# A change to a kernel

A Trainium2 kernel in raw Bass. Each change is traced through the code before it is run; then its result is given, and at the end why.

## The inputs

From the reference program:

~~~python
kernel_name = 'mk_cond_resid_d2_seqx_r4_c720a4'
~~~

The reference program's inputs, by name, type and shape:

~~~text
x: float32 [8, 256, 256]
itok_B_0_7: int32 [8]
itok_B_0_15: int32 [8]
L0_cond_wi: float32 [1024, 256]
L0_cond_wo: float32 [256, 1024]
L0_cond_common_wi_a: float32 [16, 256]
L0_cond_common_wi_b: float32 [1024, 16]
L0_cond_common_wo_a: float32 [16, 1024]
L0_cond_common_wo_b: float32 [256, 16]
L0_cond_experts_wi_a: float32 [8, 16, 256]
L0_cond_experts_wi_b: float32 [8, 1024, 16]
L0_cond_experts_wo_a: float32 [8, 16, 1024]
L0_cond_experts_wo_b: float32 [8, 256, 16]
L1_cond_fc1_w: float32 [1024, 256]
L1_cond_fc1_b: float32 [1024]
L1_cond_fc2_w: float32 [192, 1024]
L1_cond_fc2_b: float32 [192]
L1_cond_experts_w: float32 [16, 64, 1024]
L1_cond_experts_b: float32 [16, 64]
~~~

## The kernel

This version passes the check below. Parts that the changes do not touch are left out, as marked.

~~~python
from contextlib import ExitStack
import concourse.bass as bass
from concourse import mybir
P = 128
B, T, D = 8, 256, 256
F = 1024
RANK = 32
PART = 64
SHARED = D - PART
ALPHA = 2.0
DC = D // P
FC = F // P
NJ = 4
FJ = FC // NJ
PAIRS = B // 2
T2 = 2 * T
FACW = F + D
K2 = 3 * RANK
F2W = D + P
RING = 4
WARM_UP = 9
def program(nc, x, a1_table, b1_table, f2_table, experts_in, wi, wo, fc1, fc2, bias1, bias2, idx, out):
    f32, f32r, i32 = mybir.dt.float32, mybir.dt.float32r, mybir.dt.int32
    ALU = mybir.AluOpType
    ACT = mybir.ActivationFunctionType
    with ExitStack() as ctx:
        def sb(name, shape, dt=f32):
            return ctx.enter_context(nc.sbuf_tensor(name, shape, dt))
        def pb(name):
            return ctx.enter_context(nc.psum_tensor(name, [P, 512], f32))
        def sem(name):
            return ctx.enter_context(nc.semaphore(name))
        def f(ap):
            return ap.bitcast(f32)
        idx_sb = sb("idx_sb", [1, 2 * B], i32)
        x_raw = sb("x_raw", [P, 2, DC, T2])
        raw = sb("raw", [P, FC * D])
# ... lines 38 to 44 left out
        x_hi, x_lo = (sb(f"x_{s}", [P, DC, T2], f32r) for s in ("hi", "lo"))
        wi_hi, wi_lo = (sb(f"wi_{s}", [P, NJ, DC * FJ * P], f32r) for s in ("hi", "lo"))
# ... lines 47 to 60 left out
        x1 = sb("x1", [P, 2, DC, T2])
        expert_bias = sb("expert_bias", [P, 2, 2])
        ps_w = pb("ps_w")
        ps_a = [pb("ps_a0"), pb("ps_a1")]
        ps_b = pb("ps_b")
        ps_c = [pb("ps_c0"), pb("ps_c1")]
        ps_d = [pb("ps_d0"), pb("ps_d1")]
        in_idx = sem("in_idx")
        in_x = [sem("in_x0"), sem("in_x1")]
        in_wi = [sem(f"in_wi{j}") for j in range(NJ)]
        in_wo = sem("in_wo")
        in_a1 = [sem("in_a1_even"), sem("in_a1_odd")]
        in_b1 = sem("in_b1")
# ... lines 74 to 79 left out
        out_stored = sem("out_stored")
        zeroed = sem("zeroed")
        low_done, fold_done = sem("low_done"), sem("fold_done")
        a_done, b_done, c_done, d_done = sem("a_done"), sem("b_done"), sem("c_done"), sem("d_done")
        x_rounded, x_ready = sem("x_rounded"), sem("x_ready")
        wi_rounded, wi_ready = sem("wi_rounded"), sem("wi_ready")
        a1_rounded, a1_ready = sem("a1_rounded"), sem("a1_ready")
        low_rounded, low_ready = sem("low_rounded"), sem("low_ready")
        b1_rounded, b1_ready = sem("b1_rounded"), sem("b1_ready")
        f2_rounded, f2_ready = sem("f2_rounded"), sem("f2_ready")
        w_summed, w_rounded, w_ready = sem("w_summed"), sem("w_rounded"), sem("w_ready")
        h_rounded, h_ready = sem("h_rounded"), sem("h_ready")
        x1_summed, x1_rounded, x1_ready = sem("x1_summed"), sem("x1_rounded"), sem("x1_ready")
        g_made, g_rounded, g_ready = sem("g_made"), sem("g_rounded"), sem("g_ready")
        fc1_rounded, fc1_ready = sem("fc1_rounded"), sem("fc1_ready")
        fc2_rounded, fc2_ready = sem("fc2_rounded"), sem("fc2_ready")
        expert_rounded, expert_ready = sem("expert_rounded"), sem("expert_ready")
        out_made = sem("out_made")
        expert_biased = sem("expert_biased")
        def a_bank(p, i):
            return ps_c[i - 2] if p == 0 and 2 <= i < 4 else ps_a[i % 2]
        def low_bank(p):
            return ps_b if p == 0 else ps_a[1]
        def g_slot(q, k):
            if q == PAIRS - 1 and k >= RING:
                return h_hi[:, k, :], h_lo[:, k, :]
            return g_hi[:, k % RING, :], g_lo[:, k % RING, :]
        def fc2_raw():
            return raw[:, 0:FC * SHARED].rearrange("p (k n) -> p k n", k=FC)
        def expert_raw_cols(v):
            at = v * (FC * PART + 1)
            return expert_raw[:, at:at + FC * PART].rearrange("p (k n) -> p k n", k=FC)
        def expert_cols(t, v):
            return t[:, :, (1 + v) * P + PART:(2 + v) * P]
        def fc1_raw(j):
            return raw[:, j * FJ * D:(j + 1) * FJ * D].rearrange("p (k n) -> p k n", k=FJ)
        block = ctx.enter_context(nc.Block())
        @block.sync
        def _(sp):
            def row0(b):
                return sp.value_load(idx_sb[0:1, b:b + 1], min_val=0, max_val=b1_table.shape[0] - 1)
            def row1(b):
                return sp.value_load(idx_sb[0:1, B + b:B + b + 1], min_val=0, max_val=experts_in.shape[0] - 1)
            def load_idx():
                sp.dma_start(idx_sb[:, :], idx).then_inc(in_idx, 16)
            def load_first_x(c):
                sp.dma_start(x_raw[:, 0, c, :], x[0, :, c * T2:(c + 1) * T2]).then_inc(in_x[c], 16)
            def load_wi(j):
                sp.dma_start(raw[:, j * FJ * D:(j + 1) * FJ * D], wi[:, j, :]).then_inc(in_wi[j], 16)
            def load_a1(p):
                if p == 0:
                    sp.wait_ge(in_idx, 16)
                if p >= 2:
                    sp.wait_ge(a1_ready, p - 1)
                for u in range(2):
                    row = row0(2 * p + u)
                    sp.dma_start(a1_raw[:, p % 2, u, :], a1_table[bass.ds(row, 1), :, :].rearrange("a p n -> (a p) n"))\
                        .then_inc(in_a1[p % 2], 16)
            def load_b1(b):
                if b >= 2:
                    sp.wait_ge(b1_ready, b if b > 2 else 1)
                row = row0(b)
                src = b1_table[bass.ds(row, 1), :, :].rearrange("a p n -> (a p) n")
                if b == 1:
                    sp.dma_start(expert_raw[:, 0:F], src).then_inc(in_b1_second, 16)
                else:
                    sp.dma_start(b1_raw[:, :], src).then_inc(in_b1, 16)
            def load_f2(b):
                if b:
                    sp.wait_ge(f2_ready, b)
                row = row0(b)
                sp.dma_start(f2_raw[0:K2, :], f2_table[bass.ds(row, 1), :, :].rearrange("a p n -> (a p) n"))\
                    .then_inc(in_f2, 16)
            def load_wo():
                sp.dma_start(wo_raw[:, :, :], wo).then_inc(in_wo, 16)
            def load_biases():
                sp.dma_start(bias1_sb[:, :], bias1).then_inc(in_bias, 16)
                sp.dma_start(bias2_sb[:, :], bias2).then_inc(in_bias, 16)
            def load_fc1():
                sp.wait_ge(wi_ready, NJ)
                sp.dma_start(raw[:, :], fc1).then_inc(in_fc1, 16)
            def load_fc2():
                sp.wait_ge(fc1_ready, NJ)
                sp.dma_start(raw[:, 0:FC * SHARED], fc2).then_inc(in_fc2, 16)
            def load_x(p):
                if p >= 2:
                    sp.wait_ge(x1_summed, 2 * p - 2)
                for c in range(DC):
                    sp.wait_ge(in_x[c], 16 * p)
                    sp.dma_start(x_raw[:, p % 2, c, :], x[p, :, c * T2:(c + 1) * T2]).then_inc(in_x[c], 16)
            def load_expert(q):
                if q:
                    sp.wait_ge(expert_ready, 2 * q)
                    sp.wait_ge(expert_biased, q)
                else:
                    sp.wait_ge(b1_ready, 2)
                for v in range(2):
                    row = row1(2 * q + v)
                    at = v * (FC * PART + 1)
                    sp.dma_start(expert_raw[:, at:at + FC * PART + 1],
                                 experts_in[bass.ds(row, 1), :, :].rearrange("a p n -> (a p) n"))\
                        .then_inc(in_expert, 16)
            def store(q, c):
                sp.wait_ge(out_made, DC * q + c + 1)
                sp.dma_start(out[q, :, c * T2:(c + 1) * T2], x1[:, q % 2, c, :]).then_inc(out_stored, 16)
            def store_last(v):
                q = PAIRS - 1
                sp.wait_ge(out_made, DC * q + 2 + v)
                at = T2 + v * T
                sp.dma_start(out[q, :, at:at + T], x1[:, q % 2, 1, v * T:(v + 1) * T]).then_inc(out_stored, 16)
            load_first_x(0)
            load_wi(0)
            load_first_x(1)
            load_wi(1)
            load_idx()
            load_a1(0)
            load_b1(0)
            load_b1(1)
# ... lines 198 to 223 left out
            store_last(1)
            sp.wait_ge(out_stored, 16 * (DC * PAIRS + 1))
        @block.tensor
        def _(pe):
            def products(acc, w, v, start, stop):
                pe.matmul(acc, w[0], v[0], start=start, stop=False, skip_group_check=True)
                pe.matmul(acc, w[0], v[1], start=False, stop=False, skip_group_check=True)
                return pe.matmul(acc, w[1], v[0], start=False, stop=stop, skip_group_check=True)
            def a_base(p, i):
                j, o = i // FJ, i % FJ
                if i >= 2 and p == 0:
                    if i >= 4:
                        pe.wait_ge(h_ready, i - 3 if i < 6 else i - 1)
                elif i >= 2 or p:
                    pe.wait_ge(h_ready, FC * p + i - 1)
                if i == 1 and p:
                    pe.wait_ge(low_ready, p + 1)
                if p == 0 and o == 0:
                    pe.wait_ge(wi_rounded, j + 1)
                for c in range(DC):
                    w = slice((c * FJ + o) * P, (c * FJ + o + 1) * P)
                    if i == 0:
                        pe.wait_ge(x_rounded, DC * p + c + 1)
                    pe.matmul(a_bank(p, i)[:, :], wi_hi[:, j, w], x_hi[:, c, :], start=c == 0, stop=False,
                              skip_group_check=True)
                    if i == 0:
                        pe.wait_ge(x_ready, DC * p + c + 1)
                    pe.matmul(a_bank(p, i)[:, :], wi_hi[:, j, w], x_lo[:, c, :], start=False, stop=False,
                              skip_group_check=True)
                    if p == 0 and o == 0 and c == 0:
                        pe.wait_ge(wi_ready, j + 1)
                    pe.matmul(a_bank(p, i)[:, :], wi_lo[:, j, w], x_hi[:, c, :], start=False, stop=False,
                              skip_group_check=True)
            def a_experts(p, i):
                if i == 0:
                    pe.wait_ge(low_ready, p + 1)
                for u in range(2):
                    if i == 0:
                        pe.wait_ge(b1_ready, 2 * p + u + 1)
                    t = slice(u * T, (u + 1) * T)
                    mm = pe.matmul(a_bank(p, i)[:, t], b1[:, u, i * P:(i + 1) * P], low[:, t], start=False,
                                   stop=u == 1, skip_group_check=True)
                mm.then_inc(a_done, 1)
            def unit_a(p, i):
                a_base(p, i)
                a_experts(p, i)
            def unit_low(p):
                pe.wait_ge(x_ready, DC * (p + 1))
                pe.wait_ge(a1_ready, p + 1)
                if p:
                    pe.wait_ge(h_ready, FC * p)
                for u in range(2):
                    t = slice(u * T, (u + 1) * T)
                    for c in range(DC):
                        pe.matmul(low_bank(p)[:, t], a1[:, u, c, :], x_hi[:, c, t], start=u == c == 0, stop=False,
                                  skip_group_check=True)
                        mm = pe.matmul(low_bank(p)[0:K2, t], a1[:, u, c, 0:K2], x_lo[:, c, t], start=False,
                                       stop=u == c == 1, skip_group_check=True)
                mm.then_inc(low_done, 1)
            def fold(b, j):
                if j == 0:
                    pe.wait_ge(f2_ready, b + 1)
                if b or j:
                    pe.wait_ge(w_summed, NJ * b + j)
                for o in range(FJ):
                    k = j * FJ + o
                    mm = pe.matmul(ps_w[:, o * D:(o + 1) * D], f2[0:K2, D + k * P:D + (k + 1) * P], f2[0:K2, 0:D],
                                   start=True, stop=True)
                mm.then_inc(fold_done, 1)
            def unit_b(b, j):
                p, u = b // 2, b % 2
                if j == 0 and b:
                    pe.wait_ge(x1_summed, b)
                if j == 0 and b == 0:
                    pe.wait_ge(low_ready, 1)
                pe.wait_ge(w_ready, NJ * b + j + 1)
                if u == 0:
                    pe.wait_ge(h_ready, FC * p + FJ * (j + 1))
                for o in range(FJ):
                    k = j * FJ + o
                    v = slice(u * T, (u + 1) * T)
                    for c in range(DC):
                        w = slice(o * D + c * P, o * D + (c + 1) * P)
                        mm = products(ps_b[:, c * T:(c + 1) * T], (w2_hi[:, j, w], w2_lo[:, j, w]),
                                      (h_hi[:, k, v], h_lo[:, k, v]), k == c == 0, k == FC - 1)
                mm.then_inc(b_done, 1)
            def unit_c(q, k):
                if k == 0:
                    pe.wait_ge(x1_ready, 2 * q + 2)
                if q == 0 and k % FJ == 0:
                    pe.wait_ge(fc1_ready, k // FJ + 1)
                if k >= 2 or q:
                    pe.wait_ge(g_made, FC * q + k - 1)
                for c in range(DC):
                    w = slice(c * P, (c + 1) * P)
                    mm = products(ps_c[k % 2][:, :], (fc1_hi[:, k, w], fc1_lo[:, k, w]),
                                  (x1_hi[:, c, :], x1_lo[:, c, :]), c == 0, c == DC - 1)
                mm.then_inc(c_done, 1)
            def unit_d0(q, k):
                hi, lo = g_slot(q, k)
                pe.wait_ge(g_ready, FC * q + k + 1)
                if k == 0:
                    pe.wait_ge(fc2_ready, 2)
                    if q:
                        pe.wait_ge(out_made, DC * q - 1)
                products(ps_d[0][:, :], (fc2_hi[:, k, 0:P], fc2_lo[:, k, 0:P]), (hi, lo), k == 0, k == FC - 1)\
                    .then_inc(d_done, 1)
            def d1_products(q, k, v, acc, start):
                hi, lo = g_slot(q, k)
                t = slice(v * T, (v + 1) * T)
                w = slice((1 + v) * P, (2 + v) * P)
                return products(acc, (fc2_hi[:, k, w], fc2_lo[:, k, w]), (hi[:, t], lo[:, t]), start, k == FC - 1)
            def unit_d1(q, k):
                if k == 0:
                    pe.wait_ge(expert_ready, 2 * q + 2)
                    if q:
                        pe.wait_ge(out_made, DC * q)
                for v in range(2):
                    mm = d1_products(q, k, v, ps_d[1][:, v * T:(v + 1) * T], k == v == 0)
                mm.then_inc(d_done, 1)
            def unit_d(q, k):
                unit_d0(q, k)
                unit_d1(q, k)
            def warm_up():
                pe.wait_ge(zeroed, 1)
                moving = zero[:, :].unsqueeze(1).broadcast_to([P, 4, P])
                for _ in range(WARM_UP):
                    pe.matmul(ps_a[1][:, :], zero[:, :], moving, start=True, stop=True)
            def unit_d1_last(v):
                q = PAIRS - 1
                acc = (ps_d[1], ps_w)[v][:, 0:T]
                if v == 0:
                    pe.wait_ge(expert_ready, 2 * q + 2)
                    pe.wait_ge(out_made, DC * q)
                for k in range(FC):
                    mm = d1_products(q, k, v, acc, k == 0)
                mm.then_inc(d_done, 1)
            warm_up()
            a_base(0, 0)
            a_base(0, 1)
            unit_low(0)
            a_base(0, 2)
            a_base(0, 3)
            for i in range(4):
                a_experts(0, i)
            unit_a(0, 4)
            unit_a(0, 5)
            fold(0, 0)
            unit_a(0, 6)
            fold(0, 1)
            unit_a(0, 7)
            for p in range(PAIRS):
                b = 2 * p
                q = p - 1
                if p:
                    unit_a(p, 0)
                    unit_a(p, 1)
                    unit_c(q, 0)
                    unit_a(p, 2)
                    fold(b, 0)
                    unit_c(q, 1)
                    unit_a(p, 3)
                    fold(b, 1)
                    unit_c(q, 2)
                    unit_a(p, 4)
                    fold(b, 2)
                    unit_c(q, 3)
                    unit_a(p, 5)
                    fold(b, 3)
                    unit_d(q, 0)
                    unit_c(q, 4)
                    unit_a(p, 6)
                    unit_d(q, 1)
                    unit_c(q, 5)
                    unit_a(p, 7)
                    unit_d(q, 2)
                    unit_c(q, 6)
                    unit_d(q, 3)
                    unit_c(q, 7)
                hold = p == PAIRS - 1
                for j in range(NJ):
# ... lines 405 to 407 left out
                    if j:
                        fold(b + 1, j - 1)
                    if p and not (hold and j >= 2):
                        unit_d(q, 4 + j)
                for j in range(NJ):
                    unit_b(b + 1, j)
                    if j == 0:
                        fold(b + 1, NJ - 1)
                    if j == 2 and p + 1 < PAIRS:
                        unit_low(p + 1)
            q = PAIRS - 1
            unit_d(q - 1, 6)
            unit_d(q - 1, 7)
            for k in range(FC):
                unit_c(q, k)
            for k in range(FC):
# ... lines 424 to 427 left out
        def _(act):
            def round_x(p, c):
                act.wait_ge(in_x[c], 16 * (p + 1))
                if p and c == 0:
                    act.wait_ge(a_done, FC * p)
                act.activation(x_hi[:, c, :], x_raw[:, p % 2, c, :], ACT.Copy).then_inc(x_rounded, 1)
            def round_wi(j):
                act.wait_ge(in_wi[j], 16)
                act.activation(wi_hi[:, j, :], raw[:, j * FJ * D:(j + 1) * FJ * D], ACT.Copy).then_inc(wi_rounded, 1)
            def round_a1(p):
                act.wait_ge(in_a1[p % 2], 32 * (p // 2 + 1))
                if p:
                    act.wait_ge(low_done, p)
                src = a1_raw[:, p % 2, :, :].rearrange("p u (c r) -> p (u c) r", c=DC)
                dst = a1[:, :, :, 0:K2].rearrange("p u c (g r) -> p (u c) g r", g=3)
                act.activation(dst, src.unsqueeze(2).broadcast_to([P, 2 * DC, 3, RANK]), ACT.Copy)\
                    .then_inc(a1_rounded, 1)
            def round_low(p):
                act.wait_ge(low_done, p + 1)
                act.activation(low[:, :], low_bank(p)[:, :], ACT.Copy, scale=ALPHA).then_inc(low_rounded, 1)
            def round_b1(b):
                u = b % 2
                if b == 1:
                    act.wait_ge(in_b1_second, 16)
                else:
                    act.wait_ge(in_b1, 16 * max(b, 1))
                if b >= 2:
                    act.wait_ge(a_done, FC * (b // 2))
                src = expert_raw[:, 0:F] if b == 1 else b1_raw[:, :]
                act.activation(b1[:, u, :], src, ACT.Copy).then_inc(b1_rounded, 1)
            def round_f2(b):
                act.wait_ge(in_f2, 16 * (b + 1))
                if b:
                    act.wait_ge(fold_done, NJ * b)
                act.activation(f2[0:K2, :], f2_raw[0:K2, :], ACT.Copy).then_inc(f2_rounded, 1)
            def round_w(b, j):
                n = NJ * b + j
                act.wait_ge(w_summed, n + 1)
                if b:
                    act.wait_ge(b_done, n - NJ + 1)
                act.activation(w2_hi[:, j, :], w_sum[:, n % 2, :], ACT.Copy).then_inc(w_rounded, 1)
            def relu(p, i):
                act.wait_ge(a_done, FC * p + i + 1)
                if p and i == 0:
                    act.wait_ge(b_done, 2 * NJ * p)
                act.activation(h_hi[:, i, :], a_bank(p, i)[:, :], ACT.Relu).then_inc(h_rounded, 1)
            def gelu(q, k):
                n = FC * q + k
                act.wait_ge(c_done, n + 1)
                if n == 0:
                    act.wait_ge(in_bias, 32)
                if n >= 2:
                    act.wait_ge(g_ready, n - 1)
                act.activation(g_full[:, k % 2, :], ps_c[k % 2][:, :], ACT.Gelu, bias=bias1_sb[:, k:k + 1])\
                    .then_inc(g_made, 1)
                act.wait_ge(g_made, n + 1)
                if q == PAIRS - 1 and k >= RING:
                    if k == RING:
                        act.wait_ge(b_done, 2 * NJ * PAIRS)
                elif n >= RING:
                    act.wait_ge(d_done, DC * (n - RING + 1))
                act.activation(g_slot(q, k)[0], g_full[:, k % 2, :], ACT.Copy).then_inc(g_rounded, 1)
            def round_x1(b):
                p, u = b // 2, b % 2
                act.wait_ge(x1_summed, b + 1)
                if p:
                    act.wait_ge(c_done, FC * p)
                t = slice(u * T, (u + 1) * T)
                act.activation(x1_hi[:, :, t], x1[:, p % 2, :, t], ACT.Copy).then_inc(x1_rounded, 1)
            def round_fc1(j):
                act.wait_ge(in_fc1, 16)
                act.activation(fc1_hi[:, j * FJ:(j + 1) * FJ, :], fc1_raw(j), ACT.Copy).then_inc(fc1_rounded, 1)
            def round_fc2(copy):
                act.wait_ge(in_fc2, 16)
                if copy:
                    act.activation(fc2_hi[:, :, D:D + PART], fc2_raw()[:, :, P:SHARED], ACT.Copy)\
                        .then_inc(fc2_rounded, 1)
                else:
                    act.activation(fc2_hi[:, :, 0:SHARED], fc2_raw(), ACT.Copy).then_inc(fc2_rounded, 1)
            def copy_expert_bias(q):
                act.wait_ge(in_expert, 32 * (q + 1))
                if q >= 2:
                    act.wait_ge(out_made, DC * (q - 1))
                bias = expert_raw[:, :].rearrange("p (v n) -> p v n", v=2)[:, :, FC * PART]
                act.activation(expert_bias[:, q % 2, :], bias, ACT.Copy).then_inc(expert_biased, 1)
            def round_expert(q):
                act.wait_ge(in_expert, 32 * (q + 1))
                if q:
                    act.wait_ge(d_done, DC * FC * q)
                for v in range(2):
                    act.activation(expert_cols(fc2_hi, v), expert_raw_cols(v), ACT.Copy).then_inc(expert_rounded, 1)
            def load_wi(j):
                act.dma_start(raw[:, j * FJ * D:(j + 1) * FJ * D], wi[:, j, :]).then_inc(in_wi[j], 16)
            def load_table():
                act.wait_ge(zeroed, 1)
                act.activation(scratch[:, :], zero[:, 0:1], ACT.Gelu)
            load_table()
            load_wi(2)
            load_wi(3)
            round_x(0, 0)
            round_wi(0)
            round_x(0, 1)
            round_wi(1)
            round_a1(0)
            round_wi(2)
            round_wi(3)
# ... lines 534 to 605 left out
        def _(dve):
            def lo_x(p, c):
                dve.wait_ge(x_rounded, DC * p + c + 1)
                dve.tensor_tensor(x_lo[:, c, :], x_raw[:, p % 2, c, :], f(x_hi[:, c, :]), ALU.subtract)\
                    .then_inc(x_ready, 1)
            def lo_wi(j):
                dve.wait_ge(wi_rounded, j + 1)
                dve.tensor_tensor(wi_lo[:, j, :], raw[:, j * FJ * D:(j + 1) * FJ * D], f(wi_hi[:, j, :]),
                                  ALU.subtract).then_inc(wi_ready, 1)
            def lo_a1(p):
                dve.wait_ge(a1_rounded, p + 1)
                src = a1_raw[:, p % 2, :, :].rearrange("p u (c r) -> p u c r", c=DC)
                dve.tensor_tensor(a1[:, :, :, K2:P], src, f(a1[:, :, :, 0:RANK]), ALU.subtract).then_inc(a1_ready, 1)
            def lo_low(p):
                dve.wait_ge(low_rounded, p + 1)
                rows = slice(RANK, 2 * RANK)
                dve.scalar_tensor_tensor(out=low[rows, :], in0=low_bank(p)[rows, :], scalar=ALPHA,
                                         in1=f(low[rows, :]), op0=ALU.mult, op1=ALU.subtract).then_inc(low_ready, 1)
            def lo_b1(b):
                u = b % 2
                dve.wait_ge(b1_rounded, b + 1)
                rows = slice(2 * RANK, 3 * RANK)
                src = expert_raw[rows, 0:F] if b == 1 else b1_raw[rows, :]
                dve.tensor_tensor(b1[rows, u, :], src, f(b1[rows, u, :]), ALU.subtract).then_inc(b1_ready, 1)
            def lo_f2(b):
                dve.wait_ge(f2_rounded, b + 1)
                rows = slice(RANK, 2 * RANK)
                dve.tensor_tensor(f2[rows, 0:D], f2_raw[rows, 0:D], f(f2[rows, 0:D]), ALU.subtract)
                rows = slice(2 * RANK, 3 * RANK)
                dve.tensor_tensor(f2[rows, D:FACW], f2_raw[rows, D:FACW], f(f2[rows, D:FACW]), ALU.subtract)\
                    .then_inc(f2_ready, 1)
            def sum_w(b, j):
                n = NJ * b + j
                dve.wait_ge(fold_done, n + 1)
                if n == 0:
                    dve.wait_ge(in_wo, 16)
                if n >= 2:
                    dve.wait_ge(w_ready, n - 1)
                dve.scalar_tensor_tensor(out=w_sum[:, n % 2, :], in0=ps_w[:, :], scalar=ALPHA, in1=wo_raw[:, j, :],
                                         op0=ALU.mult, op1=ALU.add).then_inc(w_summed, 1)
            def lo_w(b, j):
                n = NJ * b + j
                dve.wait_ge(w_rounded, n + 1)
                dve.tensor_tensor(w2_lo[:, j, :], w_sum[:, n % 2, :], f(w2_hi[:, j, :]), ALU.subtract)\
                    .then_inc(w_ready, 1)
            def lo_h(p, i):
                dve.wait_ge(h_rounded, FC * p + i + 1)
                dve.scalar_tensor_tensor(out=h_lo[:, i, :], in0=a_bank(p, i)[:, :], scalar=0.0, in1=f(h_hi[:, i, :]),
                                         op0=ALU.max, op1=ALU.subtract).then_inc(h_ready, 1)
            def lo_g(q, k):
                hi, lo = g_slot(q, k)
                dve.wait_ge(g_rounded, FC * q + k + 1)
                dve.tensor_tensor(lo, g_full[:, k % 2, :], f(hi), ALU.subtract).then_inc(g_ready, 1)
            def sum_x1(b):
                p, u = b // 2, b % 2
                dve.wait_ge(b_done, NJ * (b + 1))
                if p >= 2 and u == 0:
                    dve.wait_ge(out_stored, 16 * DC * (p - 1))
                t = slice(u * T, (u + 1) * T)
                dve.tensor_tensor(x1[:, p % 2, :, t], ps_b[:, :].rearrange("p (c t) -> p c t", c=DC),
                                  x_raw[:, p % 2, :, t], ALU.add).then_inc(x1_summed, 1)
            def lo_x1(b):
                p, u = b // 2, b % 2
                dve.wait_ge(x1_rounded, b + 1)
                t = slice(u * T, (u + 1) * T)
                dve.tensor_tensor(x1_lo[:, :, t], x1[:, p % 2, :, t], f(x1_hi[:, :, t]), ALU.subtract)\
                    .then_inc(x1_ready, 1)
            def lo_fc1(j):
                dve.wait_ge(fc1_rounded, j + 1)
                k = slice(j * FJ, (j + 1) * FJ)
                dve.tensor_tensor(fc1_lo[:, k, :], fc1_raw(j), f(fc1_hi[:, k, :]), ALU.subtract).then_inc(fc1_ready, 1)
            def lo_fc2():
                dve.wait_ge(fc2_rounded, 2)
                dve.tensor_tensor(fc2_lo[:, :, 0:SHARED], fc2_raw(), f(fc2_hi[:, :, 0:SHARED]), ALU.subtract)\
                    .then_inc(fc2_ready, 1)
                dve.tensor_tensor(fc2_lo[:, :, D:D + PART], fc2_raw()[:, :, P:SHARED], f(fc2_hi[:, :, D:D + PART]),
                                  ALU.subtract).then_inc(fc2_ready, 1)
            def lo_expert(q):
                for v in range(2):
                    dve.wait_ge(expert_rounded, 2 * q + 1 + v)
                    dve.tensor_tensor(expert_cols(fc2_lo, v), expert_raw_cols(v), f(expert_cols(fc2_hi, v)),
                                      ALU.subtract).then_inc(expert_ready, 1)
            def out_first(q):
                if q == 0:
                    dve.wait_ge(in_bias, 32)
                dve.wait_ge(d_done, DC * FC * (q + 1) - 1 if q < PAIRS - 1 else DC * FC * q + FC)
                dve.scalar_tensor_tensor(out=x1[:, q % 2, 0, :], in0=ps_d[0][:, :], scalar=bias2_sb[:, 0:1],
                                         in1=x1[:, q % 2, 0, :], op0=ALU.add, op1=ALU.add).then_inc(out_made, 1)
            def out_half(q, v, acc):
                t = slice(v * T, (v + 1) * T)
                return dve.scalar_tensor_tensor(out=x1[:, q % 2, 1, t], in0=acc, scalar=expert_bias[:, q % 2, v:v + 1],
                                                in1=x1[:, q % 2, 1, t], op0=ALU.add, op1=ALU.add)
            def out_second(q):
                dve.wait_ge(d_done, DC * FC * (q + 1))
                dve.wait_ge(expert_biased, q + 1)
                out_half(q, 0, ps_d[1][:, 0:T])
                out_half(q, 1, ps_d[1][:, T:T2]).then_inc(out_made, 1)
            def out_last(v):
                q = PAIRS - 1
                dve.wait_ge(d_done, DC * FC * q + FC + 1 + v)
                if v == 0:
                    dve.wait_ge(expert_biased, q + 1)
                out_half(q, v, (ps_d[1], ps_w)[v][:, 0:T]).then_inc(out_made, 1)
            def clear():
                dve.memset(zero[:, :], 0.0).then_inc(zeroed, 1)
            clear()
            lo_x(0, 0)
            lo_wi(0)
            lo_x(0, 1)
            lo_wi(1)
            lo_a1(0)
            lo_wi(2)
            lo_wi(3)
# ... lines 719 to 813 left out
def kernel(**inputs):
# ... lines 815 to 817 left out
    def get(name):
        return np.asarray(inputs[name])
    x = get("x").reshape(PAIRS, 2, T, DC, P).transpose(0, 4, 3, 1, 2).reshape(PAIRS, P, DC * T2)
    wi = get("L0_cond_wi").reshape(NJ, FJ * P, DC, P).transpose(3, 0, 2, 1).reshape(P, NJ, DC * FJ * P)
# ... lines 822 to 824 left out
    def with_common(common, expert):
        return np.concatenate([np.broadcast_to(common, expert.shape), expert], axis=1)
# ... lines 827 to 830 left out
    b1 = np.tile(b1, (1, P // RANK, 1))
    f2 = np.concatenate([with_common(get("L0_cond_common_wo_b").T, get("L0_cond_experts_wo_b").transpose(0, 2, 1)),
                         with_common(get("L0_cond_common_wo_a"), get("L0_cond_experts_wo_a"))], axis=2)
    f2 = np.tile(f2, (1, K2 // RANK, 1))
# ... lines 835 to 847 left out
    for name, a in arrays.items():
        a = np.ascontiguousarray(a)
        feeds[f"{name}_dram"] = a
        args.append(nc.dram_tensor(f"{name}_dram", a.shape, mybir.dt.from_np(a.dtype), kind="ExternalInput").ap())
    args.append(nc.dram_tensor("out_dram", (PAIRS, P, DC * T2), mybir.dt.float32, kind="ExternalOutput").ap())
# ... lines 853 to 857 left out
~~~

## The check

Each version is built for the chip and then run in the instruction-level simulator with its race detector on. The run must end, and the outputs must be finite and agree with the reference within bounds. A version can fail by a data race, a semaphore race, a deadlock, NaN or inf, wrong values, a read of memory that it has not written, or a refusal by the build. The simulator fills memory that was never written with NaN and refuses most reads of bytes that still belong to an earlier tile.

## Change 1, to the kernel above

~~~diff
--- before.py
+++ after.py
@@ -67,7 +67,8 @@
         ps_d = [pb("ps_d0"), pb("ps_d1")]
         in_idx = sem("in_idx")
         in_x = [sem("in_x0"), sem("in_x1")]
-        in_wi = [sem(f"in_wi{j}") for j in range(NJ)]
+        in_first_wi = [sem("in_first_wi0"), sem("in_first_wi1")]
+        in_wi = [sem(f"in_wi{j}") for j in range(1, NJ)]
         in_wo = sem("in_wo")
         in_a1 = [sem("in_a1_even"), sem("in_a1_odd")]
         in_b1 = sem("in_b1")
@@ -80,8 +81,10 @@
         out_stored = sem("out_stored")
         zeroed = sem("zeroed")
         low_done, fold_done = sem("low_done"), sem("fold_done")
-        a_done, b_done, c_done, d_done = sem("a_done"), sem("b_done"), sem("c_done"), sem("d_done")
+        a_done, b_done, c_done = sem("a_done"), sem("b_done"), sem("c_done")
+        d0_done, d1_done = sem("d0_done"), sem("d1_done")
         x_rounded, x_ready = sem("x_rounded"), sem("x_ready")
+        first_wi_rounded, first_wi_ready = sem("first_wi_rounded"), sem("first_wi_ready")
         wi_rounded, wi_ready = sem("wi_rounded"), sem("wi_ready")
         a1_rounded, a1_ready = sem("a1_rounded"), sem("a1_ready")
         low_rounded, low_ready = sem("low_rounded"), sem("low_ready")
@@ -94,10 +97,10 @@
         fc1_rounded, fc1_ready = sem("fc1_rounded"), sem("fc1_ready")
         fc2_rounded, fc2_ready = sem("fc2_rounded"), sem("fc2_ready")
         expert_rounded, expert_ready = sem("expert_rounded"), sem("expert_ready")
-        out_made = sem("out_made")
+        out_first_made, out_second_made = sem("out_first_made"), sem("out_second_made")
         expert_biased = sem("expert_biased")
         def a_bank(p, i):
-            return ps_c[i - 2] if p == 0 and 2 <= i < 4 else ps_a[i % 2]
+            return (ps_c + ps_d)[i - 2] if p == 0 and 2 <= i < 6 else ps_a[i % 2]
         def low_bank(p):
             return ps_b if p == 0 else ps_a[1]
         def g_slot(q, k):
@@ -111,6 +114,10 @@
             return expert_raw[:, at:at + FC * PART].rearrange("p (k n) -> p k n", k=FC)
         def expert_cols(t, v):
             return t[:, :, (1 + v) * P + PART:(2 + v) * P]
+        def first_wi(t, c):
+            return t[:, 0, c * FJ * P:(c + 1) * FJ * P]
+        def first_wi_raw(c):
+            return raw[:, c * FJ * P:(c + 1) * FJ * P]
         def fc1_raw(j):
             return raw[:, j * FJ * D:(j + 1) * FJ * D].rearrange("p (k n) -> p k n", k=FJ)
         block = ctx.enter_context(nc.Block())
@@ -120,23 +127,25 @@
                 return sp.value_load(idx_sb[0:1, b:b + 1], min_val=0, max_val=b1_table.shape[0] - 1)
             def row1(b):
                 return sp.value_load(idx_sb[0:1, B + b:B + b + 1], min_val=0, max_val=experts_in.shape[0] - 1)
-            def load_idx():
-                sp.dma_start(idx_sb[:, :], idx).then_inc(in_idx, 16)
             def load_first_x(c):
                 sp.dma_start(x_raw[:, 0, c, :], x[0, :, c * T2:(c + 1) * T2]).then_inc(in_x[c], 16)
+            def load_first_wi(c):
+                sp.dma_start(first_wi_raw(c), first_wi(wi, c)).then_inc(in_first_wi[c], 16)
             def load_wi(j):
-                sp.dma_start(raw[:, j * FJ * D:(j + 1) * FJ * D], wi[:, j, :]).then_inc(in_wi[j], 16)
+                sp.dma_start(raw[:, j * FJ * D:(j + 1) * FJ * D], wi[:, j, :]).then_inc(in_wi[j - 1], 16)
             def load_a1(p):
-                if p == 0:
+                if p < 2:
                     sp.wait_ge(in_idx, 16)
-                if p >= 2:
+                else:
                     sp.wait_ge(a1_ready, p - 1)
                 for u in range(2):
                     row = row0(2 * p + u)
                     sp.dma_start(a1_raw[:, p % 2, u, :], a1_table[bass.ds(row, 1), :, :].rearrange("a p n -> (a p) n"))\
                         .then_inc(in_a1[p % 2], 16)
             def load_b1(b):
-                if b >= 2:
+                if b < 2:
+                    sp.wait_ge(in_idx, 16)
+                else:
                     sp.wait_ge(b1_ready, b if b > 2 else 1)
                 row = row0(b)
                 src = b1_table[bass.ds(row, 1), :, :].rearrange("a p n -> (a p) n")
@@ -147,6 +156,8 @@
             def load_f2(b):
                 if b:
                     sp.wait_ge(f2_ready, b)
+                else:
+                    sp.wait_ge(in_idx, 16)
                 row = row0(b)
                 sp.dma_start(f2_raw[0:K2, :], f2_table[bass.ds(row, 1), :, :].rearrange("a p n -> (a p) n"))\
                     .then_inc(in_f2, 16)
@@ -156,7 +167,8 @@
                 sp.dma_start(bias1_sb[:, :], bias1).then_inc(in_bias, 16)
                 sp.dma_start(bias2_sb[:, :], bias2).then_inc(in_bias, 16)
             def load_fc1():
-                sp.wait_ge(wi_ready, NJ)
+                sp.wait_ge(first_wi_ready, DC)
+                sp.wait_ge(wi_ready, NJ - 1)
                 sp.dma_start(raw[:, :], fc1).then_inc(in_fc1, 16)
             def load_fc2():
                 sp.wait_ge(fc1_ready, NJ)
@@ -180,18 +192,18 @@
                                  experts_in[bass.ds(row, 1), :, :].rearrange("a p n -> (a p) n"))\
                         .then_inc(in_expert, 16)
             def store(q, c):
-                sp.wait_ge(out_made, DC * q + c + 1)
+                sp.wait_ge((out_first_made, out_second_made)[c], q + 1)
                 sp.dma_start(out[q, :, c * T2:(c + 1) * T2], x1[:, q % 2, c, :]).then_inc(out_stored, 16)
             def store_last(v):
                 q = PAIRS - 1
-                sp.wait_ge(out_made, DC * q + 2 + v)
+                sp.wait_ge(out_second_made, q + 1 + v)
                 at = T2 + v * T
                 sp.dma_start(out[q, :, at:at + T], x1[:, q % 2, 1, v * T:(v + 1) * T]).then_inc(out_stored, 16)
             load_first_x(0)
-            load_wi(0)
+            load_first_wi(0)
             load_first_x(1)
+            load_first_wi(1)
             load_wi(1)
-            load_idx()
             load_a1(0)
             load_b1(0)
             load_b1(1)
@@ -229,31 +241,37 @@
                 pe.matmul(acc, w[0], v[0], start=start, stop=False, skip_group_check=True)
                 pe.matmul(acc, w[0], v[1], start=False, stop=False, skip_group_check=True)
                 return pe.matmul(acc, w[1], v[0], start=False, stop=stop, skip_group_check=True)
+            def a_half(p, i, c):
+                j, o = i // FJ, i % FJ
+                if c == 0:
+                    if p == 0 and i >= 6:
+                        pe.wait_ge(h_ready, i - 5)
+                    elif p:
+                        pe.wait_ge(h_ready, FC * p + i - 1)
+                    if i == 1 and p:
+                        pe.wait_ge(low_ready, p + 1)
+                    if p == 0 and j and o == 0:
+                        pe.wait_ge(wi_rounded, j)
+                w = slice((c * FJ + o) * P, (c * FJ + o + 1) * P)
+                if i == 0:
+                    pe.wait_ge(x_rounded, DC * p + c + 1)
+                if p == i == 0:
+                    pe.wait_ge(first_wi_rounded, c + 1)
+                pe.matmul(a_bank(p, i)[:, :], wi_hi[:, j, w], x_hi[:, c, :], start=c == 0, stop=False,
+                          skip_group_check=True)
+                if i == 0:
+                    pe.wait_ge(x_ready, DC * p + c + 1)
+                pe.matmul(a_bank(p, i)[:, :], wi_hi[:, j, w], x_lo[:, c, :], start=False, stop=False,
+                          skip_group_check=True)
+                if p == i == 0:
+                    pe.wait_ge(first_wi_ready, c + 1)
+                if p == 0 and j and o == c == 0:
+                    pe.wait_ge(wi_ready, j)
+                pe.matmul(a_bank(p, i)[:, :], wi_lo[:, j, w], x_hi[:, c, :], start=False, stop=False,
+                          skip_group_check=True)
             def a_base(p, i):
-                j, o = i // FJ, i % FJ
-                if i >= 2 and p == 0:
-                    if i >= 4:
-                        pe.wait_ge(h_ready, i - 3 if i < 6 else i - 1)
-                elif i >= 2 or p:
-                    pe.wait_ge(h_ready, FC * p + i - 1)
-                if i == 1 and p:
-                    pe.wait_ge(low_ready, p + 1)
-                if p == 0 and o == 0:
-                    pe.wait_ge(wi_rounded, j + 1)
                 for c in range(DC):
-                    w = slice((c * FJ + o) * P, (c * FJ + o + 1) * P)
-                    if i == 0:
-                        pe.wait_ge(x_rounded, DC * p + c + 1)
-                    pe.matmul(a_bank(p, i)[:, :], wi_hi[:, j, w], x_hi[:, c, :], start=c == 0, stop=False,
-                              skip_group_check=True)
-                    if i == 0:
-                        pe.wait_ge(x_ready, DC * p + c + 1)
-                    pe.matmul(a_bank(p, i)[:, :], wi_hi[:, j, w], x_lo[:, c, :], start=False, stop=False,
-                              skip_group_check=True)
-                    if p == 0 and o == 0 and c == 0:
-                        pe.wait_ge(wi_ready, j + 1)
-                    pe.matmul(a_bank(p, i)[:, :], wi_lo[:, j, w], x_hi[:, c, :], start=False, stop=False,
-                              skip_group_check=True)
+                    a_half(p, i, c)
             def a_experts(p, i):
                 if i == 0:
                     pe.wait_ge(low_ready, p + 1)
@@ -264,9 +282,6 @@
                     mm = pe.matmul(a_bank(p, i)[:, t], b1[:, u, i * P:(i + 1) * P], low[:, t], start=False,
                                    stop=u == 1, skip_group_check=True)
                 mm.then_inc(a_done, 1)
-            def unit_a(p, i):
-                a_base(p, i)
-                a_experts(p, i)
             def unit_low(p):
                 pe.wait_ge(x_ready, DC * (p + 1))
                 pe.wait_ge(a1_ready, p + 1)
@@ -325,9 +340,9 @@
                 if k == 0:
                     pe.wait_ge(fc2_ready, 2)
                     if q:
-                        pe.wait_ge(out_made, DC * q - 1)
+                        pe.wait_ge(out_first_made, q)
                 products(ps_d[0][:, :], (fc2_hi[:, k, 0:P], fc2_lo[:, k, 0:P]), (hi, lo), k == 0, k == FC - 1)\
-                    .then_inc(d_done, 1)
+                    .then_inc(d0_done, 1)
             def d1_products(q, k, v, acc, start):
                 hi, lo = g_slot(q, k)
                 t = slice(v * T, (v + 1) * T)
@@ -337,13 +352,11 @@
                 if k == 0:
                     pe.wait_ge(expert_ready, 2 * q + 2)
                     if q:
-                        pe.wait_ge(out_made, DC * q)
+                        pe.wait_ge(out_second_made, q)
+                pe.wait_ge(g_ready, FC * q + k + 1)
                 for v in range(2):
                     mm = d1_products(q, k, v, ps_d[1][:, v * T:(v + 1) * T], k == v == 0)
-                mm.then_inc(d_done, 1)
-            def unit_d(q, k):
-                unit_d0(q, k)
-                unit_d1(q, k)
+                mm.then_inc(d1_done, 1)
             def warm_up():
                 pe.wait_ge(zeroed, 1)
                 moving = zero[:, :].unsqueeze(1).broadcast_to([P, 4, P])
@@ -354,51 +367,66 @@
                 acc = (ps_d[1], ps_w)[v][:, 0:T]
                 if v == 0:
                     pe.wait_ge(expert_ready, 2 * q + 2)
-                    pe.wait_ge(out_made, DC * q)
+                    pe.wait_ge(out_second_made, q)
+                pe.wait_ge(g_ready, FC * (q + 1))
                 for k in range(FC):
                     mm = d1_products(q, k, v, acc, k == 0)
-                mm.then_inc(d_done, 1)
+                mm.then_inc(d1_done, 1)
             warm_up()
-            a_base(0, 0)
-            a_base(0, 1)
+            a_half(0, 0, 0)
+            a_half(0, 1, 0)
+            a_half(0, 0, 1)
+            a_half(0, 1, 1)
+            for i in range(2, 6):
+                a_base(0, i)
             unit_low(0)
-            a_base(0, 2)
-            a_base(0, 3)
-            for i in range(4):
+            for i in range(6):
                 a_experts(0, i)
-            unit_a(0, 4)
-            unit_a(0, 5)
             fold(0, 0)
-            unit_a(0, 6)
+            a_base(0, 6)
+            a_experts(0, 6)
             fold(0, 1)
-            unit_a(0, 7)
+            a_base(0, 7)
+            a_experts(0, 7)
             for p in range(PAIRS):
                 b = 2 * p
                 q = p - 1
                 if p:
-                    unit_a(p, 0)
-                    unit_a(p, 1)
+                    a_base(p, 0)
+                    a_experts(p, 0)
+                    a_base(p, 1)
+                    a_experts(p, 1)
                     unit_c(q, 0)
-                    unit_a(p, 2)
+                    a_base(p, 2)
+                    a_experts(p, 2)
                     fold(b, 0)
                     unit_c(q, 1)
-                    unit_a(p, 3)
+                    a_base(p, 3)
+                    a_experts(p, 3)
                     fold(b, 1)
                     unit_c(q, 2)
-                    unit_a(p, 4)
+                    a_base(p, 4)
+                    a_experts(p, 4)
                     fold(b, 2)
                     unit_c(q, 3)
-                    unit_a(p, 5)
+                    a_base(p, 5)
+                    a_experts(p, 5)
                     fold(b, 3)
-                    unit_d(q, 0)
+                    unit_d0(q, 0)
+                    unit_d1(q, 0)
                     unit_c(q, 4)
-                    unit_a(p, 6)
-                    unit_d(q, 1)
+                    a_base(p, 6)
+                    a_experts(p, 6)
+                    unit_d0(q, 1)
+                    unit_d1(q, 1)
                     unit_c(q, 5)
-                    unit_a(p, 7)
-                    unit_d(q, 2)
+                    a_base(p, 7)
+                    a_experts(p, 7)
+                    unit_d0(q, 2)
+                    unit_d1(q, 2)
                     unit_c(q, 6)
-                    unit_d(q, 3)
+                    unit_d0(q, 3)
+                    unit_d1(q, 3)
                     unit_c(q, 7)
                 hold = p == PAIRS - 1
                 for j in range(NJ):
@@ -408,7 +436,8 @@
                     if j:
                         fold(b + 1, j - 1)
                     if p and not (hold and j >= 2):
-                        unit_d(q, 4 + j)
+                        unit_d0(q, 4 + j)
+                        unit_d1(q, 4 + j)
                 for j in range(NJ):
                     unit_b(b + 1, j)
                     if j == 0:
@@ -416,8 +445,10 @@
                     if j == 2 and p + 1 < PAIRS:
                         unit_low(p + 1)
             q = PAIRS - 1
-            unit_d(q - 1, 6)
-            unit_d(q - 1, 7)
+            unit_d0(q - 1, 6)
+            unit_d1(q - 1, 6)
+            unit_d0(q - 1, 7)
+            unit_d1(q - 1, 7)
             for k in range(FC):
                 unit_c(q, k)
             for k in range(FC):
@@ -431,8 +462,11 @@
                 if p and c == 0:
                     act.wait_ge(a_done, FC * p)
                 act.activation(x_hi[:, c, :], x_raw[:, p % 2, c, :], ACT.Copy).then_inc(x_rounded, 1)
+            def round_first_wi():
+                act.wait_ge(in_first_wi[1], 16)
+                act.activation(first_wi(wi_hi, 1), first_wi_raw(1), ACT.Copy).then_inc(first_wi_rounded, 1)
             def round_wi(j):
-                act.wait_ge(in_wi[j], 16)
+                act.wait_ge(in_wi[j - 1], 16)
                 act.activation(wi_hi[:, j, :], raw[:, j * FJ * D:(j + 1) * FJ * D], ACT.Copy).then_inc(wi_rounded, 1)
             def round_a1(p):
                 act.wait_ge(in_a1[p % 2], 32 * (p // 2 + 1))
@@ -485,7 +519,8 @@
                     if k == RING:
                         act.wait_ge(b_done, 2 * NJ * PAIRS)
                 elif n >= RING:
-                    act.wait_ge(d_done, DC * (n - RING + 1))
+                    act.wait_ge(d0_done, n - RING + 1)
+                    act.wait_ge(d1_done, n - RING + 1)
                 act.activation(g_slot(q, k)[0], g_full[:, k % 2, :], ACT.Copy).then_inc(g_rounded, 1)
             def round_x1(b):
                 p, u = b // 2, b % 2
@@ -507,26 +542,30 @@
             def copy_expert_bias(q):
                 act.wait_ge(in_expert, 32 * (q + 1))
                 if q >= 2:
-                    act.wait_ge(out_made, DC * (q - 1))
+                    act.wait_ge(out_second_made, q - 1)
                 bias = expert_raw[:, :].rearrange("p (v n) -> p v n", v=2)[:, :, FC * PART]
                 act.activation(expert_bias[:, q % 2, :], bias, ACT.Copy).then_inc(expert_biased, 1)
             def round_expert(q):
                 act.wait_ge(in_expert, 32 * (q + 1))
                 if q:
-                    act.wait_ge(d_done, DC * FC * q)
+                    act.wait_ge(d0_done, FC * q)
+                    act.wait_ge(d1_done, FC * q)
                 for v in range(2):
                     act.activation(expert_cols(fc2_hi, v), expert_raw_cols(v), ACT.Copy).then_inc(expert_rounded, 1)
+            def load_idx():
+                act.dma_start(idx_sb[:, :], idx).then_inc(in_idx, 16)
             def load_wi(j):
-                act.dma_start(raw[:, j * FJ * D:(j + 1) * FJ * D], wi[:, j, :]).then_inc(in_wi[j], 16)
+                act.dma_start(raw[:, j * FJ * D:(j + 1) * FJ * D], wi[:, j, :]).then_inc(in_wi[j - 1], 16)
             def load_table():
                 act.wait_ge(zeroed, 1)
                 act.activation(scratch[:, :], zero[:, 0:1], ACT.Gelu)
+            load_idx()
             load_table()
             load_wi(2)
             load_wi(3)
             round_x(0, 0)
-            round_wi(0)
             round_x(0, 1)
+            round_first_wi()
             round_wi(1)
             round_a1(0)
             round_wi(2)
@@ -608,8 +647,15 @@
                 dve.wait_ge(x_rounded, DC * p + c + 1)
                 dve.tensor_tensor(x_lo[:, c, :], x_raw[:, p % 2, c, :], f(x_hi[:, c, :]), ALU.subtract)\
                     .then_inc(x_ready, 1)
+            def round_first_wi():
+                dve.wait_ge(in_first_wi[0], 16)
+                dve.tensor_copy(first_wi(wi_hi, 0), first_wi_raw(0)).then_inc(first_wi_rounded, 1)
+            def lo_first_wi(c):
+                dve.wait_ge(first_wi_rounded, c + 1)
+                dve.tensor_tensor(first_wi(wi_lo, c), first_wi_raw(c), f(first_wi(wi_hi, c)), ALU.subtract)\
+                    .then_inc(first_wi_ready, 1)
             def lo_wi(j):
-                dve.wait_ge(wi_rounded, j + 1)
+                dve.wait_ge(wi_rounded, j)
                 dve.tensor_tensor(wi_lo[:, j, :], raw[:, j * FJ * D:(j + 1) * FJ * D], f(wi_hi[:, j, :]),
                                   ALU.subtract).then_inc(wi_ready, 1)
             def lo_a1(p):
@@ -688,30 +734,32 @@
             def out_first(q):
                 if q == 0:
                     dve.wait_ge(in_bias, 32)
-                dve.wait_ge(d_done, DC * FC * (q + 1) - 1 if q < PAIRS - 1 else DC * FC * q + FC)
+                dve.wait_ge(d0_done, FC * (q + 1))
                 dve.scalar_tensor_tensor(out=x1[:, q % 2, 0, :], in0=ps_d[0][:, :], scalar=bias2_sb[:, 0:1],
-                                         in1=x1[:, q % 2, 0, :], op0=ALU.add, op1=ALU.add).then_inc(out_made, 1)
+                                         in1=x1[:, q % 2, 0, :], op0=ALU.add, op1=ALU.add).then_inc(out_first_made, 1)
             def out_half(q, v, acc):
                 t = slice(v * T, (v + 1) * T)
                 return dve.scalar_tensor_tensor(out=x1[:, q % 2, 1, t], in0=acc, scalar=expert_bias[:, q % 2, v:v + 1],
                                                 in1=x1[:, q % 2, 1, t], op0=ALU.add, op1=ALU.add)
             def out_second(q):
-                dve.wait_ge(d_done, DC * FC * (q + 1))
+                dve.wait_ge(d1_done, FC * (q + 1))
                 dve.wait_ge(expert_biased, q + 1)
                 out_half(q, 0, ps_d[1][:, 0:T])
-                out_half(q, 1, ps_d[1][:, T:T2]).then_inc(out_made, 1)
+                out_half(q, 1, ps_d[1][:, T:T2]).then_inc(out_second_made, 1)
             def out_last(v):
                 q = PAIRS - 1
-                dve.wait_ge(d_done, DC * FC * q + FC + 1 + v)
+                dve.wait_ge(d1_done, FC * q + 1 + v)
                 if v == 0:
                     dve.wait_ge(expert_biased, q + 1)
-                out_half(q, v, (ps_d[1], ps_w)[v][:, 0:T]).then_inc(out_made, 1)
+                out_half(q, v, (ps_d[1], ps_w)[v][:, 0:T]).then_inc(out_second_made, 1)
             def clear():
                 dve.memset(zero[:, :], 0.0).then_inc(zeroed, 1)
             clear()
+            round_first_wi()
             lo_x(0, 0)
-            lo_wi(0)
+            lo_first_wi(0)
             lo_x(0, 1)
+            lo_first_wi(1)
             lo_wi(1)
             lo_a1(0)
             lo_wi(2)
~~~

### Trace

1. Hunks in order.
- Semaphores: `in_wi` drops to three entries; `in_first_wi[0..1]`, `first_wi_rounded` and `first_wi_ready` are new. `d_done` splits into `d0_done`/`d1_done`, `out_made` into `out_first_made`/`out_second_made`.
- `a_bank(0, i)` for i=2..5 becomes ps_c0, ps_c1, ps_d0, ps_d1.
- Helpers `first_wi(t, c)` and `first_wi_raw(c)` are added.
- SP: block 0 of wi is loaded in two halves; the idx load moves to ACT; `in_idx` waits are added; the `load_fc1`, `store` and `store_last` waits change.
- PE: `a_half` is added, `a_base` loops over it, the prologue is reordered, the unit helpers are inlined, d1 gains `g_ready` waits.
- ACT: `round_first_wi` for half 1, `in_wi[j - 1]`, split d waits, `load_idx`.
- DVE: `round_first_wi` for half 0, `lo_first_wi`, `lo_wi` waits for j, output waits are split.

2. Shapes. FJ = 8/4 = 2, so one wi block has DC*FJ*P = 512 columns. `first_wi` gives 0:256 and 256:512, and `first_wi_raw` gives the same columns of `raw`. Source and destination are both [128, 256]. Block 1 starts at 512, so the halves do not touch it. The shapes agree.

3. Index row. ACT issues the DMA into `idx_sb` first and increments `in_idx` by 16. SP's `load_a1(0)` executes `sp.wait_ge(in_idx, 16)` before `value_load`, and b1 and f2 wait as well. No row is read early.

4. Banks. i=6 uses ps_a0, whose former occupant is i=0; `h_ready >= 1` covers it. i=7 uses ps_a1, occupant i=1, with `h_ready >= 2`. For p=1, i=0 the wait is 8-1 = 7, which covers i=6. `unit_low(1)` takes ps_a1 with `h_ready >= 8`. ps_c0..ps_d1 are next used by units c and d of q=0, after PE has passed `h_ready >= 8` in `unit_low(1)`. The enlarged bank set is ordered.

5. Block counters. `round_wi(1..3)` raises `wi_rounded` to 1..3 on ACT alone. PE's `wait_ge(wi_rounded, j)` and DVE's matching wait name the right block. `load_fc1` needs `first_wi_ready >= 2` and `wi_ready >= 3`, so all reads of `raw` by the low parts are finished, and each low part follows its high part.

6. Is the count on `first_wi_rounded` unambiguous? Two engines raise it:
- DVE: `dve.wait_ge(in_first_wi[0], 16)`, then `dve.tensor_copy(first_wi(wi_hi, 0), first_wi_raw(0)).then_inc(first_wi_rounded, 1)`.
- ACT: `act.wait_ge(in_first_wi[1], 16)`, then `act.activation(first_wi(wi_hi, 1), ...).then_inc(first_wi_rounded, 1)`.

PE's first half executes `pe.wait_ge(first_wi_rounded, c + 1)` with c=0, i.e. value 1, and then reads `wi_hi[:, 0, 0:128]`, which is DVE's half. The value 1 must therefore mean DVE's increment.

7. Does anything make ACT's increment follow DVE's? ACT's preceding work is `load_idx`, `load_table` (waits `zeroed`), two DMA issues, `round_x(0, 0)` and `round_x(0, 1)` (wait `in_x`). Of DVE it has observed only `zeroed`, from the memset before DVE's copy. It never waits for `in_first_wi[0]` or for the copy. Both wi halves are issued by SP in order, but that orders only the issue of the loads, not the copies. Even with both landed, DVE and ACT run independently. ACT's increment can be the first.

8. Does another PE wait close it before the read? `pe.wait_ge(x_rounded, 1)` is raised by ACT's `round_x`, which says nothing of DVE. `pe.wait_ge(x_ready, 1)` is raised by `lo_x(0, 0)`, queued behind the copy on DVE, but it stands after the first matmul has been issued. So if ACT's increment comes first, PE's wait at 1 passes and the matmul may read `wi_hi` columns that DVE has not written. Different unordered increments can meet this wait, on any timing.

9. DVE's own `lo_first_wi(0)` waits for 1 as well, and ACT's increment can meet it likewise. In `lo_first_wi(1)` and in PE's c=1 half the value 2 needs both increments, so those waits are sound. `first_wi_ready` has DVE alone as producer: values 1 and 2 mean halves 0 and 1.

10. Reordered halves. `a_half(0, 1, 0)` reads half 0 and x chunk 0, whose waits stand in `a_half(0, 0, 0)`. `a_half(0, 1, 1)` follows `a_half(0, 0, 1)`, which waits for 2 of each. Each bank starts once at c=0.

11. Split d counters. Gelu with n=4 waits for `d0_done >= 1` and `d1_done >= 1`, freeing slot 0. `round_expert(1)` waits for 8 and 8. `out_second(0)` waits for d1 at 8. In the last pair q=3 `out_last(0)` waits for 25 and `out_last(1)` for 26, matching 24 prior units plus one per half. `store_last` waits for `out_second_made` at 4 and 5, with three earlier increments. The final d0 loop is partly left out; `out_first(3)` expects 32, eight per pair. Each new counter has PE or DVE alone as its incrementer.

12. Legality and cycles. The new copy reads float32 SBUF and writes an f32r SBUF tile on DVE, as the existing subtractions write f32r tiles. It waits only for a DMA. `fold(0, 0)` still follows the experts of i=5. No cycle appears in the printed order.

13. Weighing. The single fault is the shared `first_wi_rounded`: waits for 1 can be met by either engine's increment. The unguarded read of `wi_hi` is its consequence and shows as a data race only if the ambiguous count is resolved against DVE. The forecast is that the race detector objects first to the semaphore, whose two increments are unordered on every schedule.

Verdict before the run: it fails with a semaphore race (chance of passing: 5 in 100).

### Result

The version failed with a semaphore race.

~~~text
SemaphoreRace: Activation (I-2096) increments semaphore 129:first_wi_rounded from 1 to 2 and is not ordered after DVE (I-2619)'s wait for it >= 1, which can be met by DVE (I-2615) (incremented it to 1) and also by this update: on hardware the wait may pass after either.
~~~

## Trying a fix

Steps 6 to 9 found it: in the message DVE's wait I-2619 for `first_wi_rounded` >= 1 counts DVE's I-2615, yet Activation's I-2096 can meet it. A repair can tie each half to its producer; one semaphore per half also cures PE's wait without serialising ACT behind DVE.

~~~diff
--- before.py
+++ after.py
@@ -85,5 +85,6 @@
         d0_done, d1_done = sem("d0_done"), sem("d1_done")
         x_rounded, x_ready = sem("x_rounded"), sem("x_ready")
-        first_wi_rounded, first_wi_ready = sem("first_wi_rounded"), sem("first_wi_ready")
+        first_wi_rounded = [sem("first_wi_rounded0"), sem("first_wi_rounded1")]
+        first_wi_ready = sem("first_wi_ready")
         wi_rounded, wi_ready = sem("wi_rounded"), sem("wi_ready")
         a1_rounded, a1_ready = sem("a1_rounded"), sem("a1_ready")
@@ -257,5 +258,5 @@
                     pe.wait_ge(x_rounded, DC * p + c + 1)
                 if p == i == 0:
-                    pe.wait_ge(first_wi_rounded, c + 1)
+                    pe.wait_ge(first_wi_rounded[c], 1)
                 pe.matmul(a_bank(p, i)[:, :], wi_hi[:, j, w], x_hi[:, c, :], start=c == 0, stop=False,
                           skip_group_check=True)
@@ -465,5 +466,5 @@
             def round_first_wi():
                 act.wait_ge(in_first_wi[1], 16)
-                act.activation(first_wi(wi_hi, 1), first_wi_raw(1), ACT.Copy).then_inc(first_wi_rounded, 1)
+                act.activation(first_wi(wi_hi, 1), first_wi_raw(1), ACT.Copy).then_inc(first_wi_rounded[1], 1)
             def round_wi(j):
                 act.wait_ge(in_wi[j - 1], 16)
@@ -650,7 +651,7 @@
             def round_first_wi():
                 dve.wait_ge(in_first_wi[0], 16)
-                dve.tensor_copy(first_wi(wi_hi, 0), first_wi_raw(0)).then_inc(first_wi_rounded, 1)
+                dve.tensor_copy(first_wi(wi_hi, 0), first_wi_raw(0)).then_inc(first_wi_rounded[0], 1)
             def lo_first_wi(c):
-                dve.wait_ge(first_wi_rounded, c + 1)
+                dve.wait_ge(first_wi_rounded[c], 1)
                 dve.tensor_tensor(first_wi(wi_lo, c), first_wi_raw(c), f(first_wi(wi_hi, c)), ALU.subtract)\
                     .then_inc(first_wi_ready, 1)
~~~

Each of the two semaphores now has one increment, so a wait for 1 names DVE's copy or ACT's copy and nothing else. Both PE and DVE wait on the entry of the half they read, and `load_fc1` still follows both through `first_wi_ready`. The change costs one more semaphore and adds no wait that could close a cycle. The remaining risk is a fault in the left-out order of ACT or DVE that the first message hid. Chance of passing: 90 in 100.

The patched version passed the check.

The run confirms that the patched version passes the simulator's check; it was not run on a chip. The patch cures the fault: each half's count has one producer and each reader waits on its own half. It adds no order between the DVE and ACT copies and gives up no part of the change, at the price of one more semaphore. The printed lines show no other place to mend.

## Why change 1 failed

The message shows the rule at work: an update that the wait did not count, but that could also have met it, races unless it is ordered after the wait or after the increment that the wait counted. ACT's is ordered after neither. Before the change ACT alone raised `wi_rounded`, block by block, so each count named its block.

PE's wait with c=0 has the same ambiguity, though the message does not name it. There a chip could be harmed: if ACT's increment comes first, PE may read `wi_hi` half 0 before DVE has written it (not run). DVE and ACT run independently, which permits that order. DVE's own wait is less exposed, since `lo_x(0, 0)` stands between copy and subtraction.

The trace in hindsight. Steps 6 and 7 decided it, and they hold. Step 9 found the very wait that the message names, and step 8 found PE's, where data can be harmed. Recounted: the bank waits 1, 2, 7 and 8, the last-pair waits 25 and 26, and the store waits 4 and 5 all agree with the code. The first result settles step 13's doubt whether the semaphore or the memory read would be reported first. The patched version, which differs from the failing one only in this semaphore, supports steps 4, 5, 10 and 11 as far as the check reaches. Step 11's remark on the final d0 loop rested on lines partly left out.

To carry over. When a change moves one of several increments of a counting semaphore to another engine, check that every wait for an intermediate count can be met only by the intended producer, or that the other producer's increment is ordered after that wait or after the increments it counted.
